# A change to a kernel

A Trainium2 kernel in Tile for eight cores. Each change is traced through the code before it is run; then its result is given, and at the end why.

## The kernel

This version passes the check below.

~~~python
from contextlib import ExitStack
import concourse.bass as bass
from concourse import masks, mybir
from concourse.dve_ops import TENSOR_TENSOR_REDUCE, TENSOR_TENSOR_REDUCE_ADD_ADD
from concourse.libnrt import PhysicalAddress, get_dma_mask_from_physical, logical_to_physical_core_id
F32 = mybir.dt.float32
F16 = mybir.dt.float16
BF16 = mybir.dt.bfloat16
I32 = mybir.dt.int32
U32 = mybir.dt.uint32
AF = mybir.ActivationFunctionType
OP = mybir.AluOpType
AX = mybir.AxisListType
ET = mybir.EngineType
P = 128
NB = 8
GB = 4
CAP = GB * P
D = 256
NH = 16
E = 8
HF = 512
def input_shard_spec():
    ax = ("core_a", "core_b", "hbm")
    return {"x": (ax, None, None), "ctx_1024": (ax, None, None)}
def kernel(tc, ins, outs):
    with ExitStack() as st:
        K(tc, ins, outs[0], st).run()
class K:
    def __init__(self, tc, ins, out, st):
        self.tc, self.nc, self.ins, self.out = tc, tc.nc, ins, out
        self.cp = st.enter_context(tc.sbuf_pool(name="cp", bufs=1))
        self.wk = st.enter_context(tc.sbuf_pool(name="wk", bufs=2))
    def cst(self, name, shape, dt=F32):
        return self.cp.tile(shape, dt, name=name)
    def loads(self):
        nc, ins, cst = self.nc, self.ins, self.cst
        x_d = ins["x"].rearrange("b s d -> s b d")
        c_d = ins["ctx_1024"].rearrange("b s d -> s b d")
        self.x_sb = cst("x_sb", [P, NB, D], BF16)
        self.c_sb = cst("c_sb", [P, NB, D], BF16)
        self.wn = cst("wn", [P, 4, 2, D], BF16)
        self.bo_row = cst("bo_row", [1, D], BF16)
        self.br_row = cst("br_row", [1, E], BF16)
        self.wr = cst("wr", [P, 2, E], BF16)
        self.b2r = cst("b2r", [P, E, D], BF16)
        self.w1 = cst("w1", [P, E, 2, 2 * HF], BF16)
        self.w2 = cst("w2", [P, E, 4, D], BF16)
        def wload(eng, i, n):
            eng.dma_start(out=self.wn[:, i], in_=ins["L0_xattn_W_" + n].rearrange("(h p) d -> p h d", p=P))
        A, B, C = nc.sync, nc.scalar, nc.gpsimd
        B.dma_start(out=self.c_sb[:, 0:4, :], in_=c_d[:, 0:4, :])
        A.dma_start(out=self.x_sb[:, 0:4, :], in_=x_d[:, 0:4, :])
        wload(B, 1, "k")
        wload(A, 0, "q")
        wload(B, 2, "v")
        A.dma_start(out=self.brow[64:66, :], in_=ins["L0_xattn_b_q"].rearrange("(h p) -> h p", p=P))
        A.dma_start(out=self.brow[66:68, :], in_=ins["L0_xattn_b_k"].rearrange("(h p) -> h p", p=P))
        C.dma_start(out=self.brow[68:70, :], in_=ins["L0_xattn_b_v"].rearrange("(h p) -> h p", p=P))
        C.dma_start(out=self.brow[0:64, :], in_=ins["L0_ffn_b1"].rearrange("e (m p) -> (e m) p", p=P))
        C.dma_start(out=self.bo_row[:], in_=ins["L0_xattn_b_out"].rearrange("(o d) -> o d", o=1))
        C.dma_start(out=self.br_row[:], in_=ins["L0_ffn_br"].rearrange("(o d) -> o d", o=1))
        A.dma_start(out=self.x_sb[:, 4:8, :], in_=x_d[:, 4:8, :])
        A.dma_start(out=self.c_sb[:, 4:8, :], in_=c_d[:, 4:8, :])
        wload(A, 3, "out")
        A.dma_start(out=self.wr[:], in_=ins["L0_ffn_Wr"].rearrange("(k p) e -> p k e", p=P))
        for e in range(E):
            A.dma_start(out=self.w1[:, e], in_=ins["L0_ffn_W1"][e].rearrange("(k p) h -> p k h", p=P))
            A.dma_start(out=self.w2[:, e], in_=ins["L0_ffn_W2"][e].rearrange("(k p) d -> p k d", p=P))
            if e == 0:
                A.dma_start(out=self.b2r[:], in_=ins["L0_ffn_b2"][:, :].partition_broadcast(P))
    def consts(self):
        nc, cst = self.nc, self.cst
        V, S, G = nc.vector, nc.scalar, nc.gpsimd
        S.preload_act_table_set("natural_log_exp_and_others")
        self.brow = cst("brow", [72, P], BF16)
        V.memset(self.brow[:], 0.0)
        self.epst = cst("epst", [P, 1])
        V.memset(self.epst[:], 1e-5)
        self.idb = cst("idb", [P, P], BF16)
        self.idh = cst("idh", [P, P], F16)
        masks.make_identity(nc, self.idb[:])
        V.tensor_copy(self.idh[:], self.idb[:])
        self.ones = cst("ones", [P, P], BF16)
        V.memset(self.ones[:], 1.0)
        self.mk = cst("mk", [P, 2])
        pidx = cst("pidx", [P, 1], I32)
        G.iota(pidx[:], pattern=[[0, 1]], base=0, channel_multiplier=1)
        V.tensor_scalar(out=pidx[:], in0=pidx[:], scalar1=4, scalar2=1, op0=OP.arith_shift_right, op1=OP.bitwise_and)
        V.tensor_copy(self.mk[:, 1:2], pidx[:])
        V.tensor_scalar(out=self.mk[:, 0:1], in0=self.mk[:, 1:2], scalar1=-1.0, scalar2=1.0, op0=OP.mult, op1=OP.add)
        self.va = cst("va", [P, NB, NH, 17], F16)
        V.memset(self.va[:, :, :, 16:17], 1.0)
    def consts_moe(self):
        nc, cst = self.nc, self.cst
        V, S, G = nc.vector, nc.scalar, nc.gpsimd
        ti = cst("ti", [P, P], I32)
        G.iota(ti[:], pattern=[[1, P]], base=0, channel_multiplier=-1)
        self.tri = cst("tri", [P, P], BF16)
        V.tensor_scalar(out=self.tri[:], in0=ti[:], scalar1=0, scalar2=None, op0=OP.is_gt)
        ii = cst("ii", [P, CAP], I32)
        G.iota(ii[:], pattern=[[1, CAP]], base=0, channel_multiplier=0)
        self.iof = cst("iof", [P, CAP], F16)
        V.tensor_copy(self.iof[:], ii[:])
        self.io8 = cst("io8", [P, GB, E])
        for j in range(GB):
            V.tensor_copy(self.io8[:, j], ii[:, 0:E])
        self.eoff = cst("eoff", [P, GB, E])
        V.tensor_scalar(out=self.eoff[:], in0=self.io8[:], scalar1=float(CAP), scalar2=None, op0=OP.mult)
        self.thr = cst("thr", [1, 2, E])
        for j in range(2):
            V.memset(self.thr[:, j], 128.0 * (j + 1))
        self.act = [cst("act%d" % i, [P, 4, CAP], BF16) for i in range(2)]
        self.yb = [cst("yb%d" % i, [P, 4, D], BF16) for i in range(3)]
        for t in self.act + self.yb:
            G.memset(t[:], 0.0)
    def prep_weights(self):
        nc, cst = self.nc, self.cst
        V, S, T = nc.vector, nc.scalar, nc.tensor
        bt_ps = self.mid("bt_ps", [P, 72], BF16)
        T.transpose(bt_ps[:], self.brow[:], self.idb[0:72, 0:72])
        self.bt = cst("bt", [P, 72])
        V.tensor_copy(self.bt[:], bt_ps[:])
        self.wT = cst("wT", [P, 4, 2, D], F16)
        for i in (1, 0, 2, 3):
            ps = self.mid("wt_ps", [P, 2, D], BF16)
            for oh in range(2):
                for ih in range(2):
                    T.transpose(ps[:, ih, oh * P:(oh + 1) * P], self.wn[:, i, oh, ih * P:(ih + 1) * P], self.idb[:])
            (V.tensor_copy if i % 2 else S.copy)(self.wT[:, i], ps[:])
    def prep_beff(self):
        nc, cst = self.nc, self.cst
        V, T = nc.vector, nc.tensor
        bvr = cst("bvr", [P, 2, P], F16)
        for h in range(2):
            V.tensor_copy(bvr[:, h], self.bt[:, 68 + h:69 + h].to_broadcast([P, P]))
        be_ps = self.mid("be_ps", [P, D])
        T.matmul(be_ps[:], lhsT=bvr[:, 0], rhs=self.wT[:, 3, 0, :], start=True, stop=False)
        T.matmul(be_ps[:], lhsT=bvr[:, 1], rhs=self.wT[:, 3, 1, :], start=False, stop=False)
        T.matmul(be_ps[:], lhsT=self.ones[0:1, :], rhs=self.bo_row[:], start=False, stop=True)
        self.beff = cst("beff", [1, D], F16)
        V.tensor_copy(self.beff[:], be_ps[0:1, :])
    def alloc_attn(self):
        cst = self.cst
        self.xnT = cst("xnT", [P, 2, NB * P], F16)
        self.cT = cst("cT", [P, 2, NB * P], F16)
        self.q2 = cst("q2", [P, 2, NB, 2, P], F16)
        self.kT = cst("kT", [P, 2, NB * P], F16)
        self.x2 = cst("x2", [P, NB, D])
        self.xn2 = cst("xn2", [P, NB, D], F16)
        self.rc = cst("rc", [P, NB, NH, 1])
        self.lg = cst("lg", [P, NB, E])
        self.fin = self.c_sb
    def rstd(self, mv, n, name):
        S = self.nc.scalar
        rs = self.wk.tile([P, n], F32, name=name, bufs=3)
        S.activation(rs[:], mv, AF.Ln, bias=self.epst[:])
        S.activation(rs[:], rs[:], AF.Exp, scale=-0.5)
        return rs
    def prep(self, g):
        nc, wk = self.nc, self.wk
        V, S, T, G = nc.vector, nc.scalar, nc.tensor, nc.gpsimd
        sl = slice(GB * g * P, GB * (g + 1) * P)
        for kk in range(2):
            ps = self.mid("ct_ps", [P, GB, P], BF16)
            for j in range(GB):
                T.transpose(ps[:, j], self.c_sb[:, GB * g + j, kk * P:(kk + 1) * P], self.idb[:])
            S.copy(self.cT[:, kk, sl].rearrange("p (j t) -> p j t", j=GB), ps[:])
        stt = wk.tile([P, GB, 6], F32, name="ln1_st")
        mv = wk.tile([P, GB, 2], F32, name="ln1_mv")
        for j in range(GB):
            V.bn_stats(stt[:, j], self.x_sb[:, GB * g + j])
            V.bn_aggr(mv[:, j], stt[:, j])
        rs = self.rstd(mv[:, :, 1], GB, "ln1_rs")
        xn = wk.tile([P, GB, D], F16, name="xn")
        for j in range(GB):
            (G if g else V).tensor_scalar(out=xn[:, j], in0=self.x_sb[:, GB * g + j], scalar1=mv[:, j, 0:1], scalar2=rs[:, j:j + 1],
                            op0=OP.subtract, op1=OP.mult)
        for m in range(2):
            ps = self.mid("k_ps", [P, 512])
            for kk in range(2):
                T.matmul(ps[:], lhsT=self.wT[:, 1, kk, m * P:(m + 1) * P], rhs=self.cT[:, kk, sl], start=kk == 0, stop=kk == 1)
            S.activation(self.kT[:, m, sl], ps[:], AF.Identity, bias=self.bt[:, 66 + m:67 + m])
        for kk in range(2):
            ps = self.mid("xt_ps", [P, GB, P], F16)
            for j in range(GB):
                T.transpose(ps[:, j], xn[:, j, kk * P:(kk + 1) * P], self.idh[:])
            V.tensor_copy(self.xnT[:, kk, sl].rearrange("p (j t) -> p j t", j=GB), ps[:])
        for m in range(2):
            ps = self.mid("q_ps", [P, 512])
            for kk in range(2):
                T.matmul(ps[:], lhsT=self.wT[:, 0, kk, m * P:(m + 1) * P], rhs=self.xnT[:, kk, sl], start=kk == 0, stop=kk == 1)
            qf = wk.tile([P, GB, P], F16, name="qf")
            S.activation(qf[:], ps[:].rearrange("p (j t) -> p j t", j=GB), AF.Identity, bias=self.bt[:, 64 + m:65 + m])
            for a in range(2):
                V.tensor_scalar(out=self.q2[:, m, GB * g:GB * g + GB, a, :], in0=qf[:], scalar1=self.mk[:, a:a + 1],
                                scalar2=None, op0=OP.mult)
        for j in range(GB):
            b = GB * g + j
            ps = self.mid("v_ps", [P, D])
            for kk in range(2):
                T.matmul(ps[:], lhsT=self.cT[:, kk, b * P:(b + 1) * P], rhs=self.wT[:, 2, kk, :], start=kk == 0, stop=kk == 1)
            S.copy(self.va[:, b, :, 0:16], ps[:].rearrange("p (h d) -> p h d", h=NH))
    def attn1(self, b):
        nc = self.nc
        sl = slice(b * P, (b + 1) * P)
        pT = self.wk.tile([P, NH, P], BF16, name="pT", bufs=3)
        for t in range(2):
            sp = self.big("s_ps")
            for m in range(2):
                for rr in range(2):
                    r = 2 * t + rr
                    nc.tensor.matmul(sp[:, rr * 512 + m * 256:rr * 512 + (m + 1) * 256],
                                     lhsT=self.kT[32 * r:32 * r + 32, m, sl],
                                     rhs=self.q2[32 * r:32 * r + 32, m, b].rearrange("p a t -> p (a t)"),
                                     start=True, stop=True, tile_position=(32 * r, 0))
            nc.scalar.activation(pT[:, 8 * t:8 * t + 8].rearrange("p h q -> p (h q)"), sp[:], AF.Exp, scale=0.25)
        return pT
    def attn2(self, b, pT):
        nc = self.nc
        op = self.mid("o_ps", [P, NH, 17])
        for h in range(NH):
            m, r, a = h // 8, (h % 8) // 2, h % 2
            slot = 8 * (r // 2) + 4 * (r % 2) + 2 * m + a
            nc.tensor.matmul(op[:, h, :], lhsT=pT[:, slot, :], rhs=self.va[:, b, h, :], start=True, stop=True)
        nc.vector.reciprocal(self.rc[:, b], op[:, :, 16:17])
        on = self.wk.tile([P, NH, 16], F16, name="on")
        nc.vector.tensor_mul(on[:], op[:, :, 0:16], self.rc[:, b].to_broadcast([P, NH, 16]))
        return on
    def attn3(self, b, on):
        nc, wk = self.nc, self.wk
        V, S, T = nc.vector, nc.scalar, nc.tensor
        onf = on[:].rearrange("p h d -> p (h d)")
        ps = self.mid("ot_ps", [P, 2, P], F16)
        for kk in range(2):
            T.transpose(ps[:, kk], onf[:, kk * P:(kk + 1) * P], self.idh[:])
        oT = wk.tile([P, 2, P], F16, name="oT")
        V.tensor_copy(oT[:], ps[:])
        ps = self.mid("out_ps", [P, D])
        for kk in range(2):
            T.matmul(ps[:], lhsT=oT[:, kk], rhs=self.wT[:, 3, kk, :], start=kk == 0, stop=False)
        T.matmul(ps[:], lhsT=self.ones[0:1, :], rhs=self.beff[:], start=False, stop=True)
        V.tensor_add(self.x2[:, b], ps[:], self.x_sb[:, b])
        stt = wk.tile([P, 6], F32, name="ln2_st")
        V.bn_stats(stt[:], self.x2[:, b])
        mv = wk.tile([P, 2], F32, name="ln2_mv", bufs=3)
        V.bn_aggr(mv[:], stt[:])
        rs = self.rstd(mv[:, 1:2], 1, "ln2_rs")
        nc.gpsimd.tensor_scalar(out=self.xn2[:, b], in0=self.x2[:, b], scalar1=mv[:, 0:1], scalar2=rs[:], op0=OP.subtract, op1=OP.mult)
    def attn4(self, b):
        nc, wk = self.nc, self.wk
        V, S, T = nc.vector, nc.scalar, nc.tensor
        ps = self.mid("x2t_ps", [P, 2, P], F16)
        for kk in range(2):
            T.transpose(ps[:, kk], self.xn2[:, b, kk * P:(kk + 1) * P], self.idh[:])
        xT = wk.tile([P, 2, P], F16, name="xT")
        V.tensor_copy(xT[:], ps[:])
        ps = self.mid("lg_ps", [P, E])
        for kk in range(2):
            T.matmul(ps[:], lhsT=xT[:, kk], rhs=self.wr[:, kk], start=kk == 0, stop=False)
        T.matmul(ps[:], lhsT=self.ones[0:1, :], rhs=self.br_row[:], start=False, stop=True)
        V.tensor_copy(self.lg[:, b], ps[:])
    def router(self, g):
        nc, wk = self.nc, self.wk
        V, S, T = nc.vector, nc.scalar, nc.tensor
        w = lambda name, shape, dt=F32: wk.tile(shape, dt, name=name)
        sh = [P, GB, E]
        m8, ix = w("m8", sh), w("ix", sh, U32)
        for j in range(GB):
            V.max(m8[:, j], self.lg[:, GB * g + j])
            V.max_index(ix[:, j], m8[:, j], self.lg[:, GB * g + j])
        ixf = w("ixf", [P, GB, 2])
        V.tensor_copy(ixf[:], ix[:, :, 0:2])
        m1, m2, mk = w("m1", sh), w("m2", sh), w("msk", sh, BF16)
        V.tensor_tensor(out=m1[:], in0=self.io8[:], in1=ixf[:, :, 0:1].to_broadcast(sh), op=OP.is_equal)
        V.tensor_tensor(out=m2[:], in0=self.io8[:], in1=ixf[:, :, 1:2].to_broadcast(sh), op=OP.is_equal)
        V.tensor_add(mk[:], m1[:], m2[:])
        ps = self.mid("pos_ps", [P, GB + 1, E])
        T.matmul(ps[:, 0:GB], lhsT=self.tri[:], rhs=mk[:], start=True, stop=False)
        for j in range(GB - 1):
            T.matmul(ps[:, j + 1:GB], lhsT=self.ones[:], rhs=mk[:, j:j + 1].to_broadcast([P, GB - 1 - j, E]),
                     start=False, stop=j == GB - 2)
        for j in range(GB):
            T.matmul(ps[:, GB], lhsT=self.ones[:], rhs=mk[:, j], start=j == 0, stop=j == GB - 1)
        tab = w("tab", [1, 4, E], I32)
        gt = w("gt", [1, 2, E])
        cnt = w("cnt", [1, E])
        V.tensor_scalar(out=cnt[:], in0=ps[0:1, GB], scalar1=1.0, scalar2=float(CAP), op0=OP.max, op1=OP.min)
        V.tensor_copy(tab[:, 0], cnt[:])
        V.tensor_tensor(out=gt[:], in0=cnt[:].unsqueeze(1).to_broadcast([1, 2, E]), in1=self.thr[:], op=OP.is_gt)
        V.tensor_scalar(out=tab[:, 1:3], in0=gt[:], scalar1=255.0, scalar2=1.0, op0=OP.mult, op1=OP.add)
        nb = w("nb", [1, E])
        V.scalar_tensor_tensor(out=nb[:], in0=gt[:, 1], scalar=2.0, in1=gt[:, 0], op0=OP.mult, op1=OP.add)
        V.tensor_scalar_add(tab[:, 3], nb[:], 1.0)
        self.set_c(g, tab)
        t1, pm = w("t1", sh), w("pm", sh)
        V.scalar_tensor_tensor(out=t1[:], in0=ps[:, 0:GB], scalar=1.0, in1=mk[:], op0=OP.add, op1=OP.mult)
        V.tensor_scalar_add(pm[:], t1[:], -1.0)
        off = w("off", sh)
        V.tensor_add(off[:], ps[:, 0:GB], self.eoff[:])
        rows = w("rows", [P, GB, 2])
        for k, mm in enumerate((m1, m2)):
            V.tensor_mul(mm[:], mm[:], off[:])
            V.tensor_reduce(out=rows[:, :, k:k + 1], in_=mm[:], op=OP.add, axis=AX.X)
        rix = w("rix", [P, GB, 2], U32)
        V.tensor_copy(rix[:], rows[:])
        df, s = w("df", [P, GB, 1]), w("s", [P, GB, 2])
        V.tensor_sub(df[:], m8[:, :, 1:2], m8[:, :, 0:1])
        ex, ex1 = w("ex", [P, GB, 1]), w("ex1", [P, GB, 1])
        S.activation(ex[:], df[:], AF.Exp)
        V.tensor_scalar_add(ex1[:], ex[:], 1.0)
        V.reciprocal(s[:, :, 0:1], ex1[:])
        V.tensor_mul(s[:, :, 1:2], ex[:], s[:, :, 0:1])
        return pm, rix, s, tab
    def load8(self, eng, et, ap):
        _, v = self.nc.values_load_multi_w_load_instructions(
            ap, engines=(et,), min_val=1, max_val=CAP,
            skip_runtime_bounds_check_because="the counts are clamped to 1..512 before they are stored")
        return v
    def put(self, eng, r0, shapes):
        for i in range(0, len(shapes), 4):
            eng.move_shape([eng.shape_register(r0 + i + r) for r in range(4)], shapes[i:i + 4])
    def set_c(self, g, tab):
        nc = self.nc
        for eng, et in ((nc.tensor, ET.PE), (nc.scalar, ET.Activation), (nc.vector, ET.DVE)):
            v = self.load8(eng, et, tab[0:1, 0])
            self.put(eng, 8 * g, [[(1, c)] for c in v])
            if et == ET.Activation:
                self.put(eng, 16 + 8 * g, [[(1, c), (CAP, 2)] for c in v])
    def set_n(self, tab):
        nc = self.nc
        for f in (1, 2):
            v = self.load8(nc.tensor, ET.PE, tab[0:1, f])
            self.put(nc.tensor, 8 + 8 * f, [[(1, c)] for c in v])
        v = self.load8(nc.vector, ET.DVE, tab[0:1, 3])
        self.put(nc.vector, 16, [[(1, D), (D, c)] for c in v])
        self.put(nc.vector, 24, [[(1, D), (0, c)] for c in v])
    def onehot(self, g, e, pm):
        V, G = self.nc.vector, self.nc.gpsimd
        r = V.shape_register(8 * g + e)
        oh = self.wk.tile([P, GB, CAP], BF16, name="oh", bufs=3)
        for j in range(GB):
            if j < 2:
                V.tensor_scalar(out=oh[:, j].shape_from_register(r), in0=self.iof[:].shape_from_register(r),
                                scalar1=pm[:, j, e:e + 1], scalar2=None, op0=OP.is_equal)
            else:
                G.tensor_scalar(out=oh[:, j], in0=self.iof[:], scalar1=pm[:, j, e:e + 1], scalar2=None, op0=OP.is_equal)
        return oh
    def gather(self, g, e, oh):
        nc, wk = self.nc, self.wk
        S, T = nc.scalar, nc.tensor
        rp, rs = T.shape_register(8 * g + e), S.shape_register(16 + 8 * g + e)
        ps = self.big("xg_ps")
        for kk in range(2):
            for j in range(GB):
                T.matmul(ps[:, kk * CAP:(kk + 1) * CAP].shape_from_register(rp),
                         lhsT=self.xn2[:, GB * g + j, kk * P:(kk + 1) * P], rhs=oh[:, j].shape_from_register(rp),
                         start=j == 0, stop=j == GB - 1)
        xg = wk.tile([P, 2, CAP], BF16, name="xg")
        S.activation(xg[:].rearrange("p k c -> p (k c)").shape_from_register(rs), ps[:].shape_from_register(rs), AF.Copy)
        return xg
    def up(self, g, e, m, xg):
        nc = self.nc
        V, S, T = nc.vector, nc.scalar, nc.tensor
        rv, rp, rs = V.shape_register(8 * g + e), T.shape_register(8 * g + e), S.shape_register(8 * g + e)
        ps = self.big("h_ps")
        for ag in range(2):
            mm = m + 4 * ag
            for kk in range(2):
                T.matmul(ps[:, ag * CAP:(ag + 1) * CAP].shape_from_register(rp), lhsT=self.w1[:, e, kk, mm * P:(mm + 1) * P],
                         rhs=xg[:, kk].shape_from_register(rp), start=kk == 0, stop=kk == 1)
        si = self.wk.tile([P, CAP], BF16, name="sil", bufs=3)
        gb = self.wk.tile([P, CAP], BF16, name="gb", bufs=3)
        bias = self.bt[:, e * 8 + 4 + m:e * 8 + 5 + m]
        S.activation(si[:].shape_from_register(rs), ps[:, 0:CAP].shape_from_register(rs), AF.Silu,
                     bias=self.bt[:, e * 8 + m:e * 8 + m + 1])
        if m % 2:
            V.tensor_scalar(out=gb[:].shape_from_register(rv), in0=ps[:, CAP:2 * CAP].shape_from_register(rv), scalar1=bias,
                            scalar2=None, op0=OP.add)
        else:
            S.activation(gb[:].shape_from_register(rs), ps[:, CAP:2 * CAP].shape_from_register(rs), AF.Identity, bias=bias)
        V.custom_op(TENSOR_TENSOR_REDUCE, out=self.act[e % 2][:, m].shape_from_register(rv), in0=gb[:].shape_from_register(rv),
                    in1=si[:].shape_from_register(rv), s1=1.0)
    def down(self, g, e):
        nc = self.nc
        V, T = nc.vector, nc.tensor
        act, yb = self.act[e % 2], self.yb[e % 3]
        ps = self.big("y_ps")
        for j in range(4):
            for k4 in range(4):
                o, r = ps[:, j * D:(j + 1) * D], self.w2[:, e, k4]
                if j:
                    rp = T.shape_register((16 if j == 1 else 24) + e)
                    o, r = o.shape_from_register(rp), r.shape_from_register(rp)
                T.matmul(o, lhsT=act[:, k4, j * P:(j + 1) * P], rhs=r, start=k4 == 0, stop=k4 == 3)
        r0, r1 = V.shape_register(16 + e), V.shape_register(24 + e)
        V.custom_op(TENSOR_TENSOR_REDUCE_ADD_ADD, s1=1.0, out=yb[:].rearrange("p j d -> p (j d)").shape_from_register(r0),
                    in0=ps[:].shape_from_register(r0), in1=self.b2r[:, e].unsqueeze(1).to_broadcast([P, 4, D]).shape_from_register(r1))
        nc.sync.dma_start(out=self.yd[g][e * CAP:(e + 1) * CAP, :].rearrange("(j p) d -> p j d", p=P), in_=yb[:])
    def moe(self, g, pm, tab, hooks={}):
        oh, xg = {}, {}
        self.set_n(tab)
        for e in (0, 1):
            oh[e] = self.onehot(g, e, pm)
        xg[0] = self.gather(g, 0, oh.pop(0))
        for e in range(E):
            if e + 2 < E:
                oh[e + 2] = self.onehot(g, e + 2, pm)
            self.up(g, e, 0, xg[e])
            if e + 1 < E:
                xg[e + 1] = self.gather(g, e + 1, oh.pop(e + 1))
            self.up(g, e, 1, xg[e])
            if e > 0:
                self.down(g, e - 1)
            self.up(g, e, 2, xg[e])
            self.up(g, e, 3, xg.pop(e))
            if e in hooks:
                hooks[e]()
        self.down(g, E - 1)
    def combine(self, g, rix, s):
        nc, wk = self.nc, self.wk
        V, G = nc.vector, nc.gpsimd
        for j in range(GB):
            b = GB * g + j
            ys = []
            for k in range(2):
                y = wk.tile([P, D], BF16, name="yg%d" % k, bufs=3)
                G.indirect_dma_start(out=y[:], out_offset=None, in_=self.yd[g][:, :],
                                     in_offset=bass.IndirectOffsetOnAxis(ap=rix[:, j, k:k + 1], axis=0),
                                     bounds_check=E * CAP - 1, oob_is_err=False)
                ys.append(y)
            V.scalar_tensor_tensor(out=self.x2[:, b], in0=ys[0][:], scalar=s[:, j, 0:1], in1=self.x2[:, b], op0=OP.mult, op1=OP.add)
            V.scalar_tensor_tensor(out=self.fin[:, b], in0=ys[1][:], scalar=s[:, j, 1:2], in1=self.x2[:, b], op0=OP.mult, op1=OP.add)
    def run(self):
        tc, nc = self.tc, self.nc
        self.yd = [nc.dram_tensor("yd%d" % g, [E * CAP, D], BF16) for g in range(2)]
        self.consts()
        self.loads()
        with tc.psum_pool(name="pa", bufs=2) as pp:
            self.big = lambda name: pp.tile([P, 1024], F32, name=name, tag="big")
            self.mid = lambda name, shape, dt=F32: pp.tile(shape, dt, name=name, tag="mid", bufs=4)
            self.alloc_attn()
            self.prep_weights()
            self.prep(0)
            self.prep_beff()
            pT, on, rt = {}, {}, []
            for t in range(NB + 3):
                if t < NB:
                    pT[t] = self.attn1(t)
                if 0 <= t - 1 < NB:
                    on[t - 1] = self.attn2(t - 1, pT.pop(t - 1))
                if 0 <= t - 2 < NB:
                    self.attn3(t - 2, on.pop(t - 2))
                if 0 <= t - 3 < NB:
                    self.attn4(t - 3)
                if t == 1:
                    self.prep(1)
                    self.consts_moe()
                if t - 3 == GB - 1:
                    rt.append(self.router(0))
            rt.append(self.router(1))
            tc.no_sync_barrier()
        with tc.psum_pool(name="pm", bufs=4) as pp:
            self.big = lambda name: pp.tile([P, 1024], F32, name=name, tag="big")
            self.moe(0, rt[0][0], rt[0][3])
            self.combine(0, *rt[0][1:3])
            with ExitStack() as st:
                def first():
                    self.open_send(st)
                    self.send(0)
                self.moe(1, rt[1][0], rt[1][3], {5: first})
                self.combine(1, *rt[1][1:3])
                self.send(1)
    def open_send(self, st):
        self.every = self.cst("every", [P, 8, NB, D], BF16)
        self.chunks = [[(0, GB)], [(GB + j, GB + j + 1) for j in range(GB)]]
        self.cc = st.enter_context(self.tc.collective(replica_groups=[list(range(8))], shared_outs=[self.every[:]], sems=1 + GB))
    def send(self, g):
        tc, nc, fin, out, cc, every = self.tc, self.nc, self.fin, self.out, self.cc, self.every
        out_r = out.rearrange("(r b) s d -> s r b d", b=NB)
        chunks, sems = self.chunks[g], (cc.sems[:1], cc.sems[1:])[g]
        for arm in tc.SwitchCoreId([mybir.EngineType.Pool], n=256):
            rank = arm.logical % 8
            if rank == 0:
                if g == 0:
                    cc.wait_entry_barrier(synchronizes=[every[:]])
                tot = 0
                for r in range(1, 8):
                    src = logical_to_physical_core_id(arm.logical + r, arm.node_id_4, trn_type="TRN2")
                    tot += bin(get_dma_mask_from_physical(src, arm.pa.phys)).count("1")
                for (lo, hi), sem in zip(chunks, sems):
                    cc.wait_inc(sem, tot, acquire=[every[:, :, lo:hi]])
            else:
                root = logical_to_physical_core_id(arm.logical - rank, arm.node_id_4, trn_type="TRN2")
                pa = PhysicalAddress.from_phys(root, node_id=arm.node_id_4)
                mask = get_dma_mask_from_physical(arm.pa.phys, root)
                for (lo, hi), sem in zip(chunks, sems):
                    cc.remote_dma(every[:, rank, lo:hi, :], fin[:, lo:hi, :], remote_sem=sem,
                                  pid=pa.pnc, routing_id=pa.rid, dma_engine_mask=mask)
        with tc.If(nc.sync.partition_id() == 0):
            for lo, hi in chunks:
                nc.sync.dma_start(out=out_r[:, 0, lo:hi], in_=fin[:, lo:hi])
                for b in range(lo, hi):
                    nc.sync.dma_start(out=out_r[:, 1:8, b], in_=every[:, 1:8, b])
~~~

## The check

Each version is built for the chip and then run in the instruction-level simulator with its race detector on. The run must end, and the outputs must be finite and agree with the reference within bounds. A version can fail by a data race, a semaphore race, a deadlock, NaN or inf, wrong values, a read of memory that it has not written, or a refusal by the build. The simulator fills memory that was never written with NaN and refuses most reads of bytes that still belong to an earlier tile. Tile gives a tile its slot at its first write; tiles of one tag take their slots in the order in which the code first writes them, while other ready work may be reordered; a deadlock over slots is found when the kernel is built.

## Change 1, to the kernel above

~~~diff
--- before.py
+++ after.py
@@ -30,20 +30,22 @@
     def __init__(self, tc, ins, out, st):
         self.tc, self.nc, self.ins, self.out = tc, tc.nc, ins, out
         self.cp = st.enter_context(tc.sbuf_pool(name="cp", bufs=1))
-        self.wk = st.enter_context(tc.sbuf_pool(name="wk", bufs=2))
     def cst(self, name, shape, dt=F32):
         return self.cp.tile(shape, dt, name=name)
+    def att(self, name, shape, dt=F32):
+        return self.wk.tile(shape, dt, name=name, bufs=1)
     def loads(self):
         nc, ins, cst = self.nc, self.ins, self.cst
         x_d = ins["x"].rearrange("b s d -> s b d")
         c_d = ins["ctx_1024"].rearrange("b s d -> s b d")
-        self.x_sb = cst("x_sb", [P, NB, D], BF16)
-        self.c_sb = cst("c_sb", [P, NB, D], BF16)
-        self.wn = cst("wn", [P, 4, 2, D], BF16)
+        self.x_sb = self.att("x_sb", [P, NB, D], BF16)
+        self.c_sb = self.att("c_sb", [P, NB, D], BF16)
+        self.wn = self.att("wn", [P, 4, 2, D], BF16)
         self.bo_row = cst("bo_row", [1, D], BF16)
         self.br_row = cst("br_row", [1, E], BF16)
         self.wr = cst("wr", [P, 2, E], BF16)
         self.b2r = cst("b2r", [P, E, D], BF16)
+        self.b1g = cst("b1g", [1, E, HF], BF16)
         self.w1 = cst("w1", [P, E, 2, 2 * HF], BF16)
         self.w2 = cst("w2", [P, E, 4, D], BF16)
         def wload(eng, i, n):
@@ -68,6 +70,7 @@
             A.dma_start(out=self.w1[:, e], in_=ins["L0_ffn_W1"][e].rearrange("(k p) h -> p k h", p=P))
             A.dma_start(out=self.w2[:, e], in_=ins["L0_ffn_W2"][e].rearrange("(k p) d -> p k d", p=P))
             if e == 0:
+                A.dma_start(out=self.b1g[:], in_=ins["L0_ffn_b1"][:, HF:2 * HF].unsqueeze(0))
                 A.dma_start(out=self.b2r[:], in_=ins["L0_ffn_b2"][:, :].partition_broadcast(P))
     def consts(self):
         nc, cst = self.nc, self.cst
@@ -83,22 +86,24 @@
         V.tensor_copy(self.idh[:], self.idb[:])
         self.ones = cst("ones", [P, P], BF16)
         V.memset(self.ones[:], 1.0)
+        self.onesr = cst("onesr", [1, CAP], BF16)
+        V.memset(self.onesr[:], 1.0)
         self.mk = cst("mk", [P, 2])
         pidx = cst("pidx", [P, 1], I32)
         G.iota(pidx[:], pattern=[[0, 1]], base=0, channel_multiplier=1)
         V.tensor_scalar(out=pidx[:], in0=pidx[:], scalar1=4, scalar2=1, op0=OP.arith_shift_right, op1=OP.bitwise_and)
         V.tensor_copy(self.mk[:, 1:2], pidx[:])
         V.tensor_scalar(out=self.mk[:, 0:1], in0=self.mk[:, 1:2], scalar1=-1.0, scalar2=1.0, op0=OP.mult, op1=OP.add)
-        self.va = cst("va", [P, NB, NH, 17], F16)
+        self.va = self.att("va", [P, NB, NH, 17], F16)
         V.memset(self.va[:, :, :, 16:17], 1.0)
     def consts_moe(self):
         nc, cst = self.nc, self.cst
         V, S, G = nc.vector, nc.scalar, nc.gpsimd
-        ti = cst("ti", [P, P], I32)
+        ti = self.att("ti", [P, P], I32)
         G.iota(ti[:], pattern=[[1, P]], base=0, channel_multiplier=-1)
         self.tri = cst("tri", [P, P], BF16)
         V.tensor_scalar(out=self.tri[:], in0=ti[:], scalar1=0, scalar2=None, op0=OP.is_gt)
-        ii = cst("ii", [P, CAP], I32)
+        ii = self.att("ii", [P, CAP], I32)
         G.iota(ii[:], pattern=[[1, CAP]], base=0, channel_multiplier=0)
         self.iof = cst("iof", [P, CAP], F16)
         V.tensor_copy(self.iof[:], ii[:])
@@ -110,10 +115,6 @@
         self.thr = cst("thr", [1, 2, E])
         for j in range(2):
             V.memset(self.thr[:, j], 128.0 * (j + 1))
-        self.act = [cst("act%d" % i, [P, 4, CAP], BF16) for i in range(2)]
-        self.yb = [cst("yb%d" % i, [P, 4, D], BF16) for i in range(3)]
-        for t in self.act + self.yb:
-            G.memset(t[:], 0.0)
     def prep_weights(self):
         nc, cst = self.nc, self.cst
         V, S, T = nc.vector, nc.scalar, nc.tensor
@@ -121,7 +122,7 @@
         T.transpose(bt_ps[:], self.brow[:], self.idb[0:72, 0:72])
         self.bt = cst("bt", [P, 72])
         V.tensor_copy(self.bt[:], bt_ps[:])
-        self.wT = cst("wT", [P, 4, 2, D], F16)
+        self.wT = self.att("wT", [P, 4, 2, D], F16)
         for i in (1, 0, 2, 3):
             ps = self.mid("wt_ps", [P, 2, D], BF16)
             for oh in range(2):
@@ -131,7 +132,7 @@
     def prep_beff(self):
         nc, cst = self.nc, self.cst
         V, T = nc.vector, nc.tensor
-        bvr = cst("bvr", [P, 2, P], F16)
+        bvr = self.att("bvr", [P, 2, P], F16)
         for h in range(2):
             V.tensor_copy(bvr[:, h], self.bt[:, 68 + h:69 + h].to_broadcast([P, P]))
         be_ps = self.mid("be_ps", [P, D])
@@ -142,15 +143,14 @@
         V.tensor_copy(self.beff[:], be_ps[0:1, :])
     def alloc_attn(self):
         cst = self.cst
-        self.xnT = cst("xnT", [P, 2, NB * P], F16)
-        self.cT = cst("cT", [P, 2, NB * P], F16)
-        self.q2 = cst("q2", [P, 2, NB, 2, P], F16)
-        self.kT = cst("kT", [P, 2, NB * P], F16)
+        self.xnT = self.att("xnT", [P, 2, NB * P], F16)
+        self.cT = self.att("cT", [P, 2, NB * P], F16)
+        self.q2 = self.att("q2", [P, 2, NB, 2, P], F16)
+        self.kT = self.att("kT", [P, 2, NB * P], F16)
         self.x2 = cst("x2", [P, NB, D])
         self.xn2 = cst("xn2", [P, NB, D], F16)
         self.rc = cst("rc", [P, NB, NH, 1])
         self.lg = cst("lg", [P, NB, E])
-        self.fin = self.c_sb
     def rstd(self, mv, n, name):
         S = self.nc.scalar
         rs = self.wk.tile([P, n], F32, name=name, bufs=3)
@@ -174,7 +174,7 @@
         rs = self.rstd(mv[:, :, 1], GB, "ln1_rs")
         xn = wk.tile([P, GB, D], F16, name="xn")
         for j in range(GB):
-            (G if g else V).tensor_scalar(out=xn[:, j], in0=self.x_sb[:, GB * g + j], scalar1=mv[:, j, 0:1], scalar2=rs[:, j:j + 1],
+            V.tensor_scalar(out=xn[:, j], in0=self.x_sb[:, GB * g + j], scalar1=mv[:, j, 0:1], scalar2=rs[:, j:j + 1],
                             op0=OP.subtract, op1=OP.mult)
         for m in range(2):
             ps = self.mid("k_ps", [P, 512])
@@ -228,14 +228,17 @@
         nc.vector.tensor_mul(on[:], op[:, :, 0:16], self.rc[:, b].to_broadcast([P, NH, 16]))
         return on
     def attn3(self, b, on):
-        nc, wk = self.nc, self.wk
-        V, S, T = nc.vector, nc.scalar, nc.tensor
+        nc = self.nc
         onf = on[:].rearrange("p h d -> p (h d)")
         ps = self.mid("ot_ps", [P, 2, P], F16)
         for kk in range(2):
-            T.transpose(ps[:, kk], onf[:, kk * P:(kk + 1) * P], self.idh[:])
-        oT = wk.tile([P, 2, P], F16, name="oT")
-        V.tensor_copy(oT[:], ps[:])
+            nc.tensor.transpose(ps[:, kk], onf[:, kk * P:(kk + 1) * P], self.idh[:])
+        oT = self.wk.tile([P, 2, P], F16, name="oT")
+        nc.vector.tensor_copy(oT[:], ps[:])
+        return oT
+    def attn4(self, b, oT):
+        nc, wk = self.nc, self.wk
+        V, T = nc.vector, nc.tensor
         ps = self.mid("out_ps", [P, D])
         for kk in range(2):
             T.matmul(ps[:], lhsT=oT[:, kk], rhs=self.wT[:, 3, kk, :], start=kk == 0, stop=False)
@@ -245,25 +248,28 @@
         V.bn_stats(stt[:], self.x2[:, b])
         mv = wk.tile([P, 2], F32, name="ln2_mv", bufs=3)
         V.bn_aggr(mv[:], stt[:])
-        rs = self.rstd(mv[:, 1:2], 1, "ln2_rs")
-        nc.gpsimd.tensor_scalar(out=self.xn2[:, b], in0=self.x2[:, b], scalar1=mv[:, 0:1], scalar2=rs[:], op0=OP.subtract, op1=OP.mult)
-    def attn4(self, b):
-        nc, wk = self.nc, self.wk
-        V, S, T = nc.vector, nc.scalar, nc.tensor
+        return mv, self.rstd(mv[:, 1:2], 1, "ln2_rs")
+    def attn5(self, b, mv, rs):
+        nc = self.nc
+        nc.vector.tensor_scalar(out=self.xn2[:, b], in0=self.x2[:, b], scalar1=mv[:, 0:1], scalar2=rs[:],
+                                op0=OP.subtract, op1=OP.mult)
         ps = self.mid("x2t_ps", [P, 2, P], F16)
         for kk in range(2):
-            T.transpose(ps[:, kk], self.xn2[:, b, kk * P:(kk + 1) * P], self.idh[:])
-        xT = wk.tile([P, 2, P], F16, name="xT")
-        V.tensor_copy(xT[:], ps[:])
+            nc.tensor.transpose(ps[:, kk], self.xn2[:, b, kk * P:(kk + 1) * P], self.idh[:])
+        xT = self.wk.tile([P, 2, P], F16, name="xT")
+        nc.vector.tensor_copy(xT[:], ps[:])
+        return xT
+    def attn6(self, b, xT):
+        T = self.nc.tensor
         ps = self.mid("lg_ps", [P, E])
         for kk in range(2):
             T.matmul(ps[:], lhsT=xT[:, kk], rhs=self.wr[:, kk], start=kk == 0, stop=False)
         T.matmul(ps[:], lhsT=self.ones[0:1, :], rhs=self.br_row[:], start=False, stop=True)
-        V.tensor_copy(self.lg[:, b], ps[:])
+        self.nc.vector.tensor_copy(self.lg[:, b], ps[:])
     def router(self, g):
         nc, wk = self.nc, self.wk
         V, S, T = nc.vector, nc.scalar, nc.tensor
-        w = lambda name, shape, dt=F32: wk.tile(shape, dt, name=name)
+        w = lambda name, shape, dt=F32: self.cst("%s_%d" % (name, g), shape, dt)
         sh = [P, GB, E]
         m8, ix = w("m8", sh), w("ix", sh, U32)
         for j in range(GB):
@@ -336,15 +342,12 @@
         self.put(nc.vector, 16, [[(1, D), (D, c)] for c in v])
         self.put(nc.vector, 24, [[(1, D), (0, c)] for c in v])
     def onehot(self, g, e, pm):
-        V, G = self.nc.vector, self.nc.gpsimd
+        V = self.nc.vector
         r = V.shape_register(8 * g + e)
         oh = self.wk.tile([P, GB, CAP], BF16, name="oh", bufs=3)
         for j in range(GB):
-            if j < 2:
-                V.tensor_scalar(out=oh[:, j].shape_from_register(r), in0=self.iof[:].shape_from_register(r),
-                                scalar1=pm[:, j, e:e + 1], scalar2=None, op0=OP.is_equal)
-            else:
-                G.tensor_scalar(out=oh[:, j], in0=self.iof[:], scalar1=pm[:, j, e:e + 1], scalar2=None, op0=OP.is_equal)
+            V.tensor_scalar(out=oh[:, j].shape_from_register(r), in0=self.iof[:].shape_from_register(r),
+                            scalar1=pm[:, j, e:e + 1], scalar2=None, op0=OP.is_equal)
         return oh
     def gather(self, g, e, oh):
         nc, wk = self.nc, self.wk
@@ -368,19 +371,14 @@
             mm = m + 4 * ag
             for kk in range(2):
                 T.matmul(ps[:, ag * CAP:(ag + 1) * CAP].shape_from_register(rp), lhsT=self.w1[:, e, kk, mm * P:(mm + 1) * P],
-                         rhs=xg[:, kk].shape_from_register(rp), start=kk == 0, stop=kk == 1)
+                         rhs=xg[:, kk].shape_from_register(rp), start=kk == 0, stop=kk == 1 and ag == 0)
+        T.matmul(ps[:, CAP:2 * CAP].shape_from_register(rp), lhsT=self.b1g[:, e, m * P:(m + 1) * P],
+                 rhs=self.onesr[:].shape_from_register(rp), start=False, stop=True)
         si = self.wk.tile([P, CAP], BF16, name="sil", bufs=3)
-        gb = self.wk.tile([P, CAP], BF16, name="gb", bufs=3)
-        bias = self.bt[:, e * 8 + 4 + m:e * 8 + 5 + m]
         S.activation(si[:].shape_from_register(rs), ps[:, 0:CAP].shape_from_register(rs), AF.Silu,
                      bias=self.bt[:, e * 8 + m:e * 8 + m + 1])
-        if m % 2:
-            V.tensor_scalar(out=gb[:].shape_from_register(rv), in0=ps[:, CAP:2 * CAP].shape_from_register(rv), scalar1=bias,
-                            scalar2=None, op0=OP.add)
-        else:
-            S.activation(gb[:].shape_from_register(rs), ps[:, CAP:2 * CAP].shape_from_register(rs), AF.Identity, bias=bias)
-        V.custom_op(TENSOR_TENSOR_REDUCE, out=self.act[e % 2][:, m].shape_from_register(rv), in0=gb[:].shape_from_register(rv),
-                    in1=si[:].shape_from_register(rv), s1=1.0)
+        V.custom_op(TENSOR_TENSOR_REDUCE, out=self.act[e % 2][:, m].shape_from_register(rv),
+                    in0=ps[:, CAP:2 * CAP].shape_from_register(rv), in1=si[:].shape_from_register(rv), s1=1.0)
     def down(self, g, e):
         nc = self.nc
         V, T = nc.vector, nc.tensor
@@ -434,34 +432,43 @@
     def run(self):
         tc, nc = self.tc, self.nc
         self.yd = [nc.dram_tensor("yd%d" % g, [E * CAP, D], BF16) for g in range(2)]
-        self.consts()
-        self.loads()
-        with tc.psum_pool(name="pa", bufs=2) as pp:
+        with tc.psum_pool(name="pa", bufs=2) as pp, tc.sbuf_pool(name="wa", bufs=2) as self.wk:
             self.big = lambda name: pp.tile([P, 1024], F32, name=name, tag="big")
             self.mid = lambda name, shape, dt=F32: pp.tile(shape, dt, name=name, tag="mid", bufs=4)
+            self.consts()
+            self.loads()
             self.alloc_attn()
             self.prep_weights()
             self.prep(0)
             self.prep_beff()
-            pT, on, rt = {}, {}, []
-            for t in range(NB + 3):
-                if t < NB:
-                    pT[t] = self.attn1(t)
-                if 0 <= t - 1 < NB:
-                    on[t - 1] = self.attn2(t - 1, pT.pop(t - 1))
-                if 0 <= t - 2 < NB:
-                    self.attn3(t - 2, on.pop(t - 2))
-                if 0 <= t - 3 < NB:
-                    self.attn4(t - 3)
+            st, rt = [{} for _ in range(6)], []
+            for t in range(NB + 5):
+                def stage(i, f):
+                    b = t - i
+                    if 0 <= b < NB:
+                        a = st[i - 1].pop(b) if i else ()
+                        r = f(b, *a)
+                        st[i][b] = r if isinstance(r, tuple) else (r,)
+                stage(5, self.attn6)
+                stage(0, self.attn1)
+                stage(4, self.attn5)
+                stage(3, self.attn4)
+                stage(2, self.attn3)
+                stage(1, self.attn2)
                 if t == 1:
                     self.prep(1)
                     self.consts_moe()
-                if t - 3 == GB - 1:
+                if t - 5 == GB - 1:
                     rt.append(self.router(0))
             rt.append(self.router(1))
-            tc.no_sync_barrier()
-        with tc.psum_pool(name="pm", bufs=4) as pp:
+        with tc.psum_pool(name="pm", bufs=4) as pp, tc.sbuf_pool(name="wm", bufs=2) as self.wk:
             self.big = lambda name: pp.tile([P, 1024], F32, name=name, tag="big")
+            self.act = [self.att("act%d" % i, [P, 4, CAP], BF16) for i in range(2)]
+            self.yb = [self.att("yb%d" % i, [P, 4, D], BF16) for i in range(3)]
+            for t in self.act + self.yb:
+                nc.gpsimd.memset(t[:], 0.0)
+            self.fin = self.att("fin", [P, NB, D], BF16)
+            self.every = self.att("every", [P, 8, NB, D], BF16)
             self.moe(0, rt[0][0], rt[0][3])
             self.combine(0, *rt[0][1:3])
             with ExitStack() as st:
@@ -472,7 +479,6 @@
                 self.combine(1, *rt[1][1:3])
                 self.send(1)
     def open_send(self, st):
-        self.every = self.cst("every", [P, 8, NB, D], BF16)
         self.chunks = [[(0, GB)], [(GB + j, GB + j + 1) for j in range(GB)]]
         self.cc = st.enter_context(self.tc.collective(replica_groups=[list(range(8))], shared_outs=[self.every[:]], sems=1 + GB))
     def send(self, g):
~~~

### Trace

1. The hunks, in order.
- `__init__`: the pool `wk` leaves; `att` makes a `bufs=1` tile in whatever pool `self.wk` names.
- `loads`: `x_sb`, `c_sb`, `wn` move to `att`; new `b1g` [1, 8, 512] BF16 with a sync DMA.
- `consts`, `consts_moe`: new `onesr` [1, 512]; `va`, `ti`, `ii` move; `act`, `yb` and their memsets leave.
- `prep_weights`, `prep_beff`, `alloc_attn`: `wT`, `bvr`, `xnT`, `cT`, `q2`, `kT` move; `fin = c_sb` leaves.
- `prep`: normalisation on Vector for both groups.
- `attn3`, `attn4` become `attn3` to `attn6`.
- `router`: scratch becomes `cst` tiles named per group.
- `onehot`: all four blocks on Vector, shaped by register.
- `up`: gate bias by a K=1 matmul; `gb` leaves; the custom op reads PSUM.
- `run`: pools `wa` and `wm`, six stages, `no_sync_barrier` removed; `act`, `yb`, `fin`, `every` in `wm`.
- `open_send`: the `every` allocation leaves.

2. Is `self.wk` bound before `att` is used? `with ... tc.sbuf_pool(name="wa", bufs=2) as self.wk` precedes `consts()`, which makes `va`. `brow` is made and zeroed in `consts` before `loads`. `wm` binds the name again before `act`. Each tile is made before its use.

3. `b1g`: the source `[:, HF:2 * HF].unsqueeze(0)` is [1, 8, 512], equal to the destination. HWDGE cannot cast, so could b1 have another dtype? It was previously loaded only by gpsimd. However `b_v` also goes through gpsimd while `b_q` and `b_k` go through sync into the same BF16 `brow`, and `b2` and `W1` go through sync into BF16. The queue choice therefore does not mark a cast; the parameters fit one BF16 dtype. The dtype line itself is not printed.

4. `up`, with e=0, m=0. For ag=0 the flags are start at kk=0 and stop at kk=1, in columns 0:512, one 2 KiB bank. For ag=1 start is at kk=0 and kk=1 has stop false; then `lhsT=self.b1g[:, e, m * P:(m + 1) * P]`, [1, 128], multiplies `onesr`, [1, c], with start false and stop true into columns 512:1024, the second bank. The Trainium skill's PSUM page says that a matmul without `first_mm` adds where the bit is set; the ag=1 start matmul wrote exactly c columns, so the bias adds to all of them. For m=3 the slice 384:512 is b1 column 896 onward, the former `bt` column e*8+7. The values agree.

5. The custom op takes `in0=ps[:, CAP:2 * CAP]` from PSUM and `si` from SBUF. One PSUM tensor input is legal, and `down` uses the related op in that form. Output is BF16 in SBUF, so the narrow PSUM write rule is not touched. Scalar reads bank 0 of the tile while Vector reads bank 1 after `si`; both wait on the matmuls through Tile.

6. `onehot`: Vector register `8 * g + e` holds [(1, c)], and `gather` reads `oh[:, j]` with the tensor engine's register of the same count. Columns past c are neither written nor read. `xg` is written as (1, c), (512, 2) and read as c per half. No stale column enters.

7. `act`: `down` reads `act[:, k4, j * P:(j + 1) * P]`, whole blocks past c, so it needs initial contents. `nc.gpsimd.memset(t[:], 0.0)` over `self.act + self.yb` stands before `moe(0)`. The `yb` DMA of all 4 blocks is covered likewise. Later experts leave finite old rows, which the indices do not select.

8. The stages, by hand. At t=0 only attn1(0) runs. At t=1: attn1(1), attn2(0), then `prep(1)`. At t=4, attn1(4) reads `kT` of group 1, written at t=1. At t=5: attn6(0), attn1(5), attn5(1), attn4(2), attn3(3), attn2(4). At t=12: attn6(7) alone. Each `st[i - 1].pop(b)` finds the tuple stored a trip earlier; `attn4` returns (mv, rs), matching `attn5(b, mv, rs)`. Router(0) comes at t=8, after attn6(3); router(1) follows t=12.

9. Could slots lock? `oT[b]` is consumed by attn4 before attn3 writes the next one; `xT`, `on` and `mv` likewise, since later stages are called first. `pT` is written before the previous one is read: two live, three slots. `mid` has four slots, and each tile is drained within its stage. No cycle forms.

10. Could router scratch be lost at the end of `wa`? `pm`, `rix`, `s` and `tab` are now `cst`, with suffixes `_0` and `_1`, so they outlive it. `x2`, `xn2`, `lg` and `bt` are `cst` too. Everything left in `wa` but `ii` and `ti` (x_sb, c_sb, wT, kT, q2, va among it) is last read by attention or prep. `ii` and `ti` are last read in `consts_moe`. `combine` now writes `fin`, not `c_sb`.

11. Space, in KiB per partition. Persistent: w1 32, w2 16, b1g 8, x2 8, b2r 4, xn2 4, small tiles under 12. `wm`: every 32, oh 12, act 8, yb 6, fin 4, xg 4, sil 3, yg 3. `wa`: about 44 fixed plus about 22 rotating. Even all three together stay well below 208.

12. Does removing `tc.no_sync_barrier()` leave pool reuse unordered? Its name promises no semaphore wait, so it ordered only scheduling. Tile makes a release per tile that depends on all its accessors, and the next owner of the slot waits on it; that covers `pa` to `pm` in PSUM and `wa` to `wm`. Shape registers: `set_n` to `down` had no such barrier inside `moe`, so nothing rested on it there.

13. `every` is the delicate move: peers write rank 0's copy, which can now lie on bytes of `wa`. Can a peer write while rank 0 still reads attention tiles? `shared_outs=[self.every[:]]` names the buffer to the collective, opened in the hook at e=5 of `moe(1)`, after `combine(0)`; rank 0 has `wait_entry_barrier(synchronizes=[every[:]])`. How the ready signal waits on the slot is not printed. Only rows 1:8 are read, after `wait_inc(..., acquire=...)`; row 0 comes from `fin`. The collective's stack closes inside the `wm` pool.

14. Vector now does `xn2` and the normalisations, with per-partition scalars `mv` and `rs`; Tile adds the waits, and operands span all partitions from 0. This closes.

15. No printed line yields a failure. The riskiest access is the remote write into `every` over reused bytes, closed by `shared_outs` with the entry barrier; if that fails, a race would be met first. The gate-bias matmul is closed by the start flag at ag=1, kk=0. The forecast is a pass, with the remainder mostly on `every`.

Verdict before the run: it passes the check (chance of passing: 71 in 100).

### Result

The version was refused by the build.

~~~text
AssertionError: this matmul with shape_from_register operands is refused. Verified on hardware, with 128 partitions in rhs and in out at tile_position (0, 0): bf16 without a perf_mode; fp8 DoubleRow / DoubleRowSwInterleave without is_transpose. Got perf_mode=None, rhs dtype bfloat16, 1 partitions in rhs and 128 in out at (0, 0), is_transpose=false on TRN2
~~~

## Trying a fix

The message refuses a matmul whose operands use `shape_from_register`: the form verified for bf16 has 128 partitions in rhs and in out, and this one has 1 in rhs and 128 in out. Only the gate-bias matmul that the change added to `up` fits: `rhs=self.onesr[:].shape_from_register(rp)` with `onesr` [1, CAP], and `b1g` [1, E, HF] as `lhsT`. The other register-shaped matmuls read `oh`, `xg` and `w2`, all on 128 partitions; the K=1 matmuls with `beff` and `br_row` use no register. A repair that keeps the register-shaped operands has to contract over 128 partitions and still add each bias once. Zeroing a 128-row `b1g`, loading the biases into row 0 and giving `onesr` 128 rows of ones does so. An unshaped K=1 matmul would also avoid this refusal, but would write all 512 columns whatever the count.

~~~diff
--- before.py
+++ after.py
@@ -46,5 +46,6 @@
         self.wr = cst("wr", [P, 2, E], BF16)
         self.b2r = cst("b2r", [P, E, D], BF16)
-        self.b1g = cst("b1g", [1, E, HF], BF16)
+        self.b1g = cst("b1g", [P, E, HF], BF16)
+        nc.vector.memset(self.b1g[:], 0.0)
         self.w1 = cst("w1", [P, E, 2, 2 * HF], BF16)
         self.w2 = cst("w2", [P, E, 4, D], BF16)
@@ -71,5 +72,5 @@
             A.dma_start(out=self.w2[:, e], in_=ins["L0_ffn_W2"][e].rearrange("(k p) d -> p k d", p=P))
             if e == 0:
-                A.dma_start(out=self.b1g[:], in_=ins["L0_ffn_b1"][:, HF:2 * HF].unsqueeze(0))
+                A.dma_start(out=self.b1g[0:1], in_=ins["L0_ffn_b1"][:, HF:2 * HF].unsqueeze(0))
                 A.dma_start(out=self.b2r[:], in_=ins["L0_ffn_b2"][:, :].partition_broadcast(P))
     def consts(self):
@@ -87,5 +88,5 @@
         self.ones = cst("ones", [P, P], BF16)
         V.memset(self.ones[:], 1.0)
-        self.onesr = cst("onesr", [1, CAP], BF16)
+        self.onesr = cst("onesr", [P, CAP], BF16)
         V.memset(self.onesr[:], 1.0)
         self.mk = cst("mk", [P, 2])
~~~

The bias matmul now has bf16 operands with 128 partitions in rhs and out. Row 0 contributes the bias times one and 127 rows contribute zero, so the sum is unchanged. Tile orders the memset before the load of row 0. Space stays equal, because a one-partition tile already reserves 8 KiB and 1 KiB on every partition. The remaining risk is a fault hidden behind the refusal: the custom op reading PSUM, or `every` on reused bytes. Chance of passing: 72 in 100.

The patched version passed the check.

The run confirms that `up` builds with 128 rows in `onesr` and `b1g`, and that the values hold; the patched version was not run on a chip. The patch cures the fault for the check and gives up only the one-row contraction, replaced by 127 zero rows, plus a memset of `b1g` that its load has to wait for. The contraction over 128 partitions is needed only while the bias matmul keeps its register-shaped operands; the unshaped K=1 alternative was not tested. Neither hidden risk that the forecast named appeared.

## Why change 1 failed

The deciding rule is the builder's, and it comes from the message: it accepts a matmul with `shape_from_register` operands only in the listed forms, and a bf16 contraction over one row is not among them. Before the change the gate bias was added by Vector's `tensor_scalar` or Scalar's `activation`, so `up` had no such matmul; its register-shaped ones took `xg`, which fills every partition.

On a chip. The build refuses this version, so no program exists and nothing reaches a chip.

The trace in hindsight. Step 4 went wrong. It wrote that `self.b1g[:, e, m * P:(m + 1) * P]`, "[1, 128], multiplies `onesr`, [1, c]", and then examined only the accumulate flags and bias columns. It assumed that a one-partition matmul stays legal when its operands carry `shape_from_register`.

The printed code showed a difference. The one-row matmuls of the passing kernel, such as `lhsT=self.ones[0:1, :], rhs=self.br_row[:]`, have fixed shapes, and its register-shaped ones do not contract over one row. That made the new combination suspect; the exact limit appears only in the message.

Step 11 ended on a false sentence: its own figures, 72 for the named persistent tiles, 72 for `wm` and about 66 for `wa`, already add up to 210 KiB before the small tiles, so all three together do not stay below 208. The space suffices because the `with` block of `wa` ends before `wm` is opened, and the larger pair, the persistent tiles with `wm`, needs under 156.

Step 15 repeated the gap of step 4 when it called the gate-bias matmul closed by its start flag. It ranked the remote write into `every` as riskiest. The patched version keeps that placement and passed the check, so the fear was not borne out there.

To carry over. When a change adds a matmul whose operands use `shape_from_register`, compare its dtype, `perf_mode`, tile position and the partitions of `rhs` and `out` with the forms the builder accepts; a one-row bias matmul with fixed shapes does not show that the register-shaped one is allowed.
